# Rework of the kernel's start-up: pad fills, index, weight and bias loads, first-chunk gather indices, and the order of setup on each engine

A Trainium2 kernel in raw Bass, reviewed for correctness before it was run.

## The reference

~~~python
import numpy as np
import jax
import jax.numpy as jnp
def _softmax(x, axis=-1):
    return jax.nn.softmax(x, axis=axis)
def _gelu(x):
    return jax.nn.gelu(x, approximate=True)
def _silu(x):
    return jax.nn.silu(x)
def _sigmoid(x):
    return jax.nn.sigmoid(x)
def _layernorm(x, axis=-1, eps=1e-05):
    m = jnp.mean(x, axis=axis, keepdims=True)
    v = jnp.var(x, axis=axis, keepdims=True)
    return (x - m) / jnp.sqrt(v + eps)
def _scatter_add(tgt, idx, src, axis=0):
    return tgt.at[idx].add(src)
def _segment_sum(src, seg, n):
    return jax.ops.segment_sum(src, seg, n)
kernel_name = 'mk_gnn_preln_d1_gnn_r64_1d95f7'
def setup_inputs(seed: int=0):
    np.random.seed(seed)
    _w = jnp.asarray
    def _rec_inputs():
        import jax
        import jax.numpy as jnp
        _gk = jax.random.key(seed)
        x = -0.0009044 + 1 * jax.random.normal(jax.random.fold_in(_gk, 1), (100000, 32), jnp.float32)
        src = jax.random.randint(jax.random.fold_in(_gk, 2), (25000,), 0, 100000, jnp.int32)
        dst = jnp.minimum((100000 * jax.random.uniform(jax.random.fold_in(_gk, 3), (25000,)) ** 2.0).astype(jnp.int32), 99999)
        _o = jnp.argsort(dst, stable=True)
        src = src[_o]
        dst = dst[_o]
        edge_attr3_2x32 = -8.16379e-05 + 0.999858 * jax.random.normal(jax.random.fold_in(_gk, 12), (25000, 2, 32), jnp.float32)
        return (x, src, dst, edge_attr3_2x32)
    x, src, dst, edge_attr3_2x32 = _rec_inputs()
    def _L0_gnn_setup():
        import jax, jax.numpy as jnp
        import numpy as np
        N = 50000
        E = 25000
        H = 2
        F = 32
        IN = 32
        OUT = 32
        NEG_SLOPE = 0.2
        key = jax.random.key(seed)
        ks = jax.random.split(key, 11)
        s = 0.1
        return {'feat': jax.random.normal(ks[0], (N, IN), jnp.float32), 'r_feat': jax.random.normal(ks[1], (E, H, F), jnp.float32), 'src': jax.random.randint(ks[2], (E,), 0, N), 'dst': jax.random.randint(ks[3], (E,), 0, N), 'W1': jax.random.normal(ks[4], (IN, OUT), jnp.float32) * s, 'b1': jnp.zeros((OUT,), jnp.float32), 'W2s': jax.random.normal(ks[5], (IN, H * F), jnp.float32) * s, 'b2s': jnp.zeros((H * F,), jnp.float32), 'W2d': jax.random.normal(ks[6], (IN, H * F), jnp.float32) * s, 'b2d': jnp.zeros((H * F,), jnp.float32), 'attn': jax.random.normal(ks[7], (1, H, F), jnp.float32) * s}
    _L0_gnn_all = _L0_gnn_setup()
    _L0_gnn_in = {k: v for k, v in _L0_gnn_all.items() if k in ('W1', 'b1', 'W2s', 'b2s', 'W2d', 'b2d', 'attn')}
    del _L0_gnn_all
    return {'x': x, 'src': src, 'dst': dst, 'edge_attr3_2x32': edge_attr3_2x32, 'L0_gnn_W1': _L0_gnn_in['W1'], 'L0_gnn_b1': _L0_gnn_in['b1'], 'L0_gnn_W2s': _L0_gnn_in['W2s'], 'L0_gnn_b2s': _L0_gnn_in['b2s'], 'L0_gnn_W2d': _L0_gnn_in['W2d'], 'L0_gnn_b2d': _L0_gnn_in['b2d'], 'L0_gnn_attn': _L0_gnn_in['attn']}
def reference(x, src, dst, edge_attr3_2x32, L0_gnn_W1, L0_gnn_b1, L0_gnn_W2s, L0_gnn_b2s, L0_gnn_W2d, L0_gnn_b2d, L0_gnn_attn):
    import jax
    import jax.numpy as jnp
    def _L0_gnn_ref(feat, r_feat, src, dst, W1, b1, W2s, b2s, W2d, b2d, attn):
        import jax, jax.numpy as jnp
        import numpy as np
        N = 50000
        E = 25000
        H = 2
        F = 32
        IN = 32
        OUT = 32
        NEG_SLOPE = 0.2
        n = feat.shape[0]
        feat_src = (feat @ W2s + b2s).reshape(n, H, F)
        feat_dst = (feat @ W2d + b2d).reshape(n, H, F)
        en = feat_src[src]
        ev = feat_dst[dst]
        e = jax.nn.leaky_relu(en + ev, negative_slope=NEG_SLOPE)
        e = jnp.sum(e * attn, axis=-1, keepdims=True)
        m = jax.ops.segment_max(e, dst, num_segments=n)
        m = jnp.where(jnp.isfinite(m), m, 0.0)
        ee = jnp.exp(e - m[dst])
        denom = jax.ops.segment_sum(ee, dst, num_segments=n)
        alpha = ee / jnp.maximum(denom[dst], 1e-09)
        msg = jax.nn.softmax(en * r_feat * alpha, axis=-1)
        g_agg = jax.ops.segment_sum(msg, dst, num_segments=n)
        g_sum = jnp.sum(g_agg, axis=1)
        rst = (feat + g_sum) @ W1 + b1
        return rst
    h = jnp.maximum(_layernorm(x, axis=-1), 0.0)
    x = x + _L0_gnn_ref(h, edge_attr3_2x32, src, dst, L0_gnn_W1, L0_gnn_b1, L0_gnn_W2s, L0_gnn_b2s, L0_gnn_W2d, L0_gnn_b2d, L0_gnn_attn)
    return x
_drawn_inputs = setup_inputs
def setup_inputs(seed=0):
    import zlib
    import numpy as np
    out = dict(_drawn_inputs(seed))
    spreads = {'L0_gnn_b1': (0.0, 0.1), 'L0_gnn_b2s': (0.0, 0.8), 'L0_gnn_b2d': (0.0, 0.8)}
    factors = {'edge_attr3_2x32': 8.0, 'L0_gnn_W2s': 8.0, 'L0_gnn_W2d': 8.0, 'L0_gnn_attn': 8.0}
    for name, (base, spread) in spreads.items():
        noise = np.random.default_rng([zlib.crc32(name.encode()), seed]).standard_normal(out[name].shape)
        drawn = base * np.exp(spread * noise) if base else spread * noise
        out[name] = jnp.asarray(drawn.astype(out[name].dtype))
    for name, factor in factors.items():
        out[name] = (out[name] * factor).astype(out[name].dtype)
    return out
~~~

## The kernel before

This version passed the check below.

Parts that the change does not touch are left out, as marked.

~~~python
import concourse.bass as bass
from concourse import mybir
from contextlib import ExitStack
def gnn_kernel(nc, x, src, dst, edge_attr, W1, b1, W2s, b2s, W2d, b2d, attn, out):
    fp32, bf16, i32 = mybir.dt.float32, mybir.dt.bfloat16, mybir.dt.int32
    ALU, ACT, AX = mybir.AluOpType, mybir.ActivationFunctionType, mybir.AxisListType
    ds = bass.ds
    N, F = x.shape
    E, H, _ = edge_attr.shape
    HF = H * F
    P = 128
    G = P // F
    EPS, SLOPE = 1e-5, 0.2
    C = -(-E // P)
    LASTROW = E - (P - 1) * C
    CC = 28
    K = C // CC
    assert C == K * CC
    NOWHERE = 2 * N
    COLS = (16, 12)
    OFF = (0, 16)
    UNITS = tuple([(c, min(2 * G, n - c)) for c in range(0, n, 2 * G)] for n in COLS)
    UPC = sum(len(u) for u in UNITS)
    BIG = 1.5e38
    SP_ = 2500
    SN = E // SP_
    KEY = 1 << 15
    assert SN * SP_ == E and P * C < KEY
    PN = 125
    NN = N // PN
    PA = 112
    U = 4 * G
    MU = NN // U // K
    MU0 = NN // U - (K - 1) * MU
    MN, MN0 = MU * U, MU0 * U
    assert NN == MN0 + (K - 1) * MN and MU <= MU0 and N == PN * NN
    MS = 4
    x_n = x.rearrange("(p n) f -> p n f", p=PN)
    out_n = out.rearrange("(p n) f -> p n f", p=PN)
    BIAS_STEPS = 9
    WEIGHT_DMAS = 16 * (3 * G + 4 * 3 + 1)
    r_e = edge_attr.rearrange("e h f -> e (h f)")
    ctx = ExitStack()
    with ctx:
        def sb(name, shape, dt=fp32):
            return ctx.enter_context(nc.sbuf_tensor(name, shape, dt))
        def pb(name):
            return ctx.enter_context(nc.psum_tensor(name, [P, 512], fp32))
        def sem(name):
            return ctx.enter_context(nc.semaphore(name))
        ident = sb("ident", [P, P])
        w2s_blocks = sb("w2s_blocks", [P, G * HF])
        w2d_blocks = sb("w2d_blocks", [P, G * HF])
        w1_blocks = sb("w1_blocks", [P, G * F])
        ones = sb("ones", [P, P], bf16)
        BIAS = {"b2s": (0, G * HF), "b2sd": (G * HF, 2 * G * HF), "b1": (2 * G * HF, 2 * G * HF + G * F)}
        NB = 2 * G * HF + G * F
        PARTS = (0, 32, 64)
        bias = sb("bias", [P, NB])
        bias_rest = sb("bias_rest", [P, NB])
        b2d_row = sb("b2d_row", [P, G * HF])
        bias_parts = sb("bias_parts", [P, NB], bf16)
        bias_part = sb("bias_part", [P, 3, NB], bf16)
        attn_all = sb("attn_all", [P, HF])
        eps = sb("eps", [P, 1])
        src_idx = sb("src_idx", [P, C], i32)
        dst_ext = sb("dst_ext", [P, C + 2], i32)
        dst_f = sb("dst_f", [P, C + 2])
        idx_s = [sb(f"idx_s{b}", [P, COLS[b]], i32) for b in (0, 1)]
        idx_d = [sb(f"idx_d{b}", [P, COLS[b]], i32) for b in (0, 1)]
        cont = sb("cont", [P, C])
        cnext = sb("cnext", [P, C])
        last = sb("last", [P, C])
        head = sb("head", [P, C])
        tail = sb("tail", [P, C])
# ... lines 76 to 159 left out
        ps_s = pb("ps_s")
        ps_b = pb("ps_b")
        ps_tm = pb("ps_tm")
        ps_om = [pb(f"ps_om{j}") for j in (0, 1)]
        ps_row = pb("ps_row")
        src_sorted = nc.dram_tensor("src_sorted", [P * C, 1], i32, kind="Internal").ap()
        dst_sorted = nc.dram_tensor("dst_sorted", [P * C, 1], i32, kind="Internal").ap()
        attr_sorted = nc.dram_tensor("attr_sorted", [P * C, HF], fp32, kind="Internal").ap()
        s_zero = sem("s_zero")
        s_idx = sem("s_idx")
        s_w = sem("s_w")
        s_attr = sem("s_attr")
        s_ident = sem("s_ident")
        s_const = sem("s_const")
        s_load = [sem(f"s_load{h}") for h in (0, 1)]
        s_store = [sem(f"s_store{h}") for h in (0, 1)]
        s_flag0 = sem("s_flag0")
        s_downs = sem("s_downs")
        s_down = sem("s_down")
        s_flag = sem("s_flag")
        s_iota = sem("s_iota")
        s_others = sem("s_others")
        s_prep = sem("s_prep")
        s_differ = sem("s_differ")
        s_count = sem("s_count")
        s_piece = sem("s_piece")
        s_place = sem("s_place")
        s_col = sem("s_col")
        s_colscat = sem("s_colscat")
        s_go = sem("s_go")
        s_reload = sem("s_reload")
        s_setup = sem("s_setup")
        s_bias = sem("s_bias")
        s_whole = sem("s_whole")
        s_ends = sem("s_ends")
        s_rowt = sem("s_rowt")
        s_ring = sem("s_ring")
        s_begun = sem("s_begun")
        s_gather = [sem(f"s_gather{b}") for b in (0, 1)]
        s_kept = sem("s_kept")
        s_esum = sem("s_esum")
# ... lines 201 to 275 left out
        THIRD = ((1, 0), (0, COLS[1]))
# ... lines 277 to 283 left out
        def biased(which):
            c0, c1 = BIAS[which]
            return bias_parts[:, c0:c1]
        def unit_end(k, b):
            return UPC * k + unit_no[b, len(UNITS[b]) - 1] + 1
        block = ctx.enter_context(nc.Block())
        @block.sync
        def _(sp):
            sp.wait_ge(s_zero, 1)
            sp.dma_start(src_idx[0:P - 1, 0:C], src[0:(P - 1) * C].rearrange("(p c) -> p c", c=C)).then_inc(s_idx, 16)
            sp.dma_start(src_idx[P - 1:P, 0:LASTROW], src[(P - 1) * C:E].rearrange("(p c) -> p c", p=1)).then_inc(s_idx, 16)
            sp.dma_start(dst_ext[0:1, 1:C + 2], dst[0:C + 1].rearrange("(p c) -> p c", p=1)).then_inc(s_idx, 16)
            inner = bass.AP(tensor=dst.tensor, offset=dst.offset + C - 1, ap=[[C, P - 2], [1, C + 2]])
            sp.dma_start(dst_ext[1:P - 1, 0:C + 2], inner).then_inc(s_idx, 16)
            sp.dma_start(dst_ext[P - 1:P, 0:LASTROW + 1],
                         dst[(P - 1) * C - 1:E].rearrange("(p c) -> p c", p=1)).then_inc(s_idx, 16)
            def move(n0, u0, u1, out_of_x):
                for p0, p1 in ((0, PA), (PA, PN)):
                    here = xm[p0:p1, u0 * U:u1 * U, :]
                    if out_of_x:
                        sp.dma_start(here, x_n[p0:p1, ds(n0 + u0 * U, (u1 - u0) * U), :]).then_inc(s_load[u0 > 0], 16)
                    else:
                        sp.dma_start(out_n[p0:p1, ds(n0 + u0 * U, (u1 - u0) * U), :], here).then_inc(s_store[u0 > 0], 16)
            move(0, 0, MS, True)
            move(0, MS, MU0, True)
            sp.wait_ge(s_zero, 2)
            for p0, p1, c in ((0, PA, C), (PA, P - 1, C), (P - 1, P, LASTROW)):
                sp.dma_start(er[p0:p1, 0:c, :],
                             r_e[p0 * C:p0 * C + (p1 - p0 - 1) * C + c, :].rearrange("(p c) j -> p c j", c=c)
                             ).then_inc(s_attr, 16)
            def turn(m, n0, units, u_end, more=True):
                for h, (u0, u1) in enumerate(((0, MS), (MS, units))):
                    sp.wait_ge(s_done, u_end - units + u1)
                    move(n0, u0, u1, False)
                    if more:
                        sp.wait_ge(s_store[h], 32 * (m + 1))
                        move(n0 + units * U, u0, u1 if h == 0 else MU, True)
            turn(0, 0, MU0, MU0)
# ... lines 322 to 325 left out
        def _(pool):
            nc.gpsimd.memset(ident[:], 0.0).then_inc(s_ident, 1)
            pool.wait_ge(s_ident, 1)
            nc.gpsimd.affine_select(out=ident[:], in_=ident[:], compare_op=ALU.not_equal, fill=1.0, base=0,
                                    pattern=[[-1, P]], channel_multiplier=1).then_inc(s_ident, 1)
            pool.wait_ge(s_flag, 1)
            flag = pool.value_load(unsorted[0:1, 0:1], min_val=0, max_val=1)
            with pool.If(flag != 0):
                nc.gpsimd.iota(iota_i, pattern=[[1, C]], base=0, channel_multiplier=C).then_inc(s_iota, 1)
                nc.gpsimd.iota(iota_o, pattern=[[1, SP_]], base=0, channel_multiplier=0).then_inc(s_iota, 1)
                with pool.Fori(0, SN) as j:
                    nc.gpsimd.dma_start(others, dst[ds(j * SP_, SP_)].rearrange("(a c) -> a c", a=1).to_broadcast([P, SP_])
                                        ).then_inc(s_others, 16)
                    pool.wait_ge(s_piece, j + 1)
                    pool.sem_inc(s_go, 1)
                with pool.Fori(0, C) as c:
                    pool.wait_ge(s_col, 4 * c + 4)
                    pool.sem_inc(s_go, 1)
                    for sorted_, col in ((src_sorted, col_src[:]), (dst_sorted, col_dst[:]), (attr_sorted, col_attr[:])):
                        nc.gpsimd.indirect_dma_start(sorted_, bass.IndirectOffsetOnAxis(ap=col_place[:], axis=0), col, None,
                                                     bounds_check=P * C - 1, oob_is_err=False).then_inc(s_colscat, 16)
                pool.wait_ge(s_colscat, 3 * 16 * C)
                rows_of = lambda v, w: v.rearrange("(p c) w -> p (c w)", p=P)
                nc.gpsimd.dma_start(src_idx[:, 0:C], rows_of(src_sorted, 1)).then_inc(s_reload, 16)
                nc.gpsimd.dma_start(flat2(er), rows_of(attr_sorted, HF)).then_inc(s_reload, 16)
                one = lambda a, b: dst_sorted[a:b, :].rearrange("(p c) w -> p (c w)", p=1)
                nc.gpsimd.dma_start(dst_ext[0:1, 1:C + 2], one(0, C + 1)).then_inc(s_reload, 16)
                nc.gpsimd.dma_start(dst_ext[P - 1:P, 0:C + 1], one((P - 1) * C - 1, P * C)).then_inc(s_reload, 16)
                nc.gpsimd.dma_start(dst_ext[1:P - 1, 0:C + 2],
                                    bass.AP(tensor=dst_sorted.tensor, offset=dst_sorted.offset + C - 1, ap=[[C, P - 2], [1, C + 2]])
                                    ).then_inc(s_reload, 16)
            def gather(k):
                for b in (0, 1):
                    pool.wait_ge(s_ring, 2 * k + b + 1)
                    if later(k):
                        pool.wait_ge(s_ecent, 2 * k + b - 1)
                        pool.wait_ge(s_kept, 2 * k + b - 1)
                    pool.sem_inc(s_begun, 1)
                    for j in range(COLS[b]):
                        for side, idx in ((0, idx_s[b]), (1, idx_d[b])):
                            nc.gpsimd.indirect_dma_start(
                                xe[b][:, side, j, :], None, x,
                                bass.IndirectOffsetOnAxis(ap=idx[:, j:j + 1], axis=0)).then_inc(s_gather[b], 16)
            chunks(pool, gather)
            for h in (0, 1):
                pool.wait_ge(s_store[h], 32 * K)
            def scatter(k):
                for place3, (b, _) in enumerate(THIRD):
                    pool.wait_ge(s_scidx, 2 * k + place3 + 1)
                    pool.wait_ge(s_row, unit_end3(k, b))
                    pool.sem_inc(s_begun, 1)
                    for j in range(COLS[b]):
                        nc.gpsimd.indirect_dma_start(
                            out, bass.IndirectOffsetOnAxis(ap=ring[b][:, j:j + 1], axis=0),
                            rows[b][:, j, :], None, bounds_check=N - 1, oob_is_err=False).then_inc(s_scat[b], 16)
            chunks(pool, scatter)
            pool.wait_ge(s_fixs, 1)
            nc.gpsimd.indirect_dma_start(
                out, bass.IndirectOffsetOnAxis(ap=fix_idx[:], axis=0), fix_rows[:], None,
                bounds_check=N - 1, oob_is_err=False).then_inc(s_fixed, 16)
            for b in (0, 1):
                pool.wait_ge(s_scat[b], 16 * COLS[b] * K)
            pool.wait_ge(s_fixed, 16)
        @block.scalar
        def _(act):
            act.wait_ge(s_const, 1)
            for c in range(G):
                for dest, w in ((w2s_blocks, W2s), (w2d_blocks, W2d), (w1_blocks, W1)):
                    m = w.shape[1]
                    act.dma_start(dest[c * F:(c + 1) * F, c * m:(c + 1) * m], w).then_inc(s_w, 16)
            for p in PARTS:
                for dest, c0, v in ((bias, BIAS["b2s"][0], b2s), (bias, BIAS["b2sd"][0], b2s), (bias, BIAS["b1"][0], b1),
                                    (b2d_row, 0, b2d)):
                    m = v.shape[0]
                    act.dma_start(dest[p:p + 1, c0:c0 + G * m].rearrange("p (c m) -> p c m", m=m),
                                  v.rearrange("(a c m) -> a c m", a=1, c=1).to_broadcast([1, G, m])).then_inc(s_w, 16)
            act.dma_start(attn_all[:], attn.rearrange("a h f -> a (h f)").to_broadcast([P, HF])).then_inc(s_w, 16)
            def node_square(units, t):
                act.wait_ge(s_mcent, t)
                nc.scalar.activation(sqm[0:PN, 0:units * U, :], xcm[0:PN, 0:units * U, :], ACT.Square).then_inc(s_msq, 1)
            def node_sqrt(units, t):
                act.wait_ge(s_mvar, t)
                nc.scalar.activation(stdm[0:PN, 0:units * U], varm[0:PN, 0:units * U], ACT.Sqrt, scale=1.0 / F,
                                     bias=eps[0:PN, :]).then_inc(s_mstd, 1)
            def node_relu(units, u0):
                for j in units:
                    act.wait_ge(s_tm, u0 + j + 1)
                    if not isinstance(u0, int) or u0 + j - 1 > 0:
                        act.wait_ge(s_om, u0 + j - (j > 0))
                    nc.scalar.activation(htm[j % 2][:], ps_tm[:, 0:4 * PN], ACT.Relu).then_inc(s_htm, 1)
            def edge_relu(k, b, i):
                c, n = UNITS[b][i]
                q = UPC * k + unit_no[b, i]
                act.wait_ge(s_te, q + 1)
                if later(k) or unit_no[b, i] > 1:
                    act.wait_ge(s_b, q - 1)
                nc.scalar.activation(hte[unit_no[b, i] % 2][:, 0:n * 2 * F], ps_te[:, 0:n * 2 * F], ACT.Relu).then_inc(s_hte, 1)
            def edge_small(k, b, i):
                c, n = UNITS[b][i]
                q = UPC * k + unit_no[b, i]
                act.wait_ge(s_s, q + 1)
                if later(k) or unit_no[b, i]:
                    act.wait_ge(s_leak, q)
                nc.scalar.activation(small_s[:, 0:n * HF], ps_s[:, 0:n * HF], ACT.Copy,
                                     scale=SLOPE).then_inc(s_small, 1)
# ... lines 431 to 433 left out
            def chunk(k):
                for b in (0, 1):
                    t = 2 * k + b + 1
                    act.wait_ge(s_gather[b], 16 * 2 * COLS[b] * (k + 1))
                    nc.scalar.activation(base[:, ds(k * CC + OFF[b], COLS[b]), :], xe[b][:, 1, :, :],
                                         ACT.Copy).then_inc(s_kept, 1)
                    act.wait_ge(s_ecent, t)
                    nc.scalar.activation(sqe[b][:], xce[b][:], ACT.Square).then_inc(s_esq, 1)
# ... lines 442 to 456 left out
            chunks_and_last(act, chunk)
            act.wait_ge(s_less, 1)
            nc.scalar.activation(prob[:], prob[:], ACT.Exp).then_inc(s_exp, 1)
            def third(k):
                for place3, (b, off) in enumerate(THIRD):
                    t = 2 * k + place3 + 1
                    if later(k):
                        act.wait_ge(s_run, t - 2)
                    nc.scalar.activation(
                        cont_f[b][:, :, 1:COLS[b]],
                        cont[:, ds(k * CC + off + 1, COLS[b] - 1)].rearrange("p (a c) -> p a c", a=1).to_broadcast([P, F, COLS[b] - 1]),
                        ACT.Copy).then_inc(s_contf, 1)
                    act.wait_ge(s_z, t)
                    nc.scalar.activation(z[b], z[b], ACT.Exp).then_inc(s_ez, 1)
                    act.wait_ge(s_run, t)
                    nc.scalar.activation(run_t[b], run[b][:].rearrange("p f c -> p c f"), ACT.Copy).then_inc(s_runt, 1)
                    for i, (c, n) in enumerate(UNITS[b]):
                        q = UPC * k + unit_no3[b, i]
                        act.wait_ge(s_tu, q + 1)
                        if later(k) or unit_no3[b, i]:
                            act.wait_ge(s_ou, q)
                        nc.scalar.activation(ut[:, 0:n * F], ps_te[:, 0:n * F], ACT.Copy).then_inc(s_ut, 1)
            chunks(act, third)
        @block.tensor
        def _(pe):
            pe.wait_ge(s_downs, 1)
            nc.tensor.matmul(ps_row[0:1, 0:1], downs[:], ones_col[:], start=True, stop=True).then_inc(s_down, 1)
            pe.wait_ge(s_ident, 2)
            pe.wait_ge(s_w, WEIGHT_DMAS)
            pe.wait_ge(s_const, 2)
            pe.wait_ge(s_bias, BIAS_STEPS)
            def node_units(units, t, u0):
                pe.wait_ge(s_mnorm, t)
                def transposes(j):
                    if not isinstance(u0, int) or u0 + j > 0:
                        pe.wait_ge(s_htm, u0 + j)
                    for g in range(4):
                        a = j * U + g * G
                        m = nc.tensor.transpose(ps_tm[:, g * PN:(g + 1) * PN],
                                                xcm[0:PN, a:a + G, :].rearrange("p a f -> p (a f)"),
# ... lines 497 to 499 left out
                for j in units:
                    if j + 1 < len(units):
                        transposes(j + 1)
                    if not isinstance(u0, int) or u0 + j > 1:
                        pe.wait_ge(s_done, u0 + j - 1)
                    pe.wait_ge(s_htm, u0 + j + 1)
                    for g in range(4):
                        o = ps_om[j % 2][0:PN, g * P:(g + 1) * P]
                        nc.tensor.matmul(o, ones[:, 0:PN], biased("b1"), start=True, stop=False)
                        m = nc.tensor.matmul(o, htm[j % 2][:, g * PN:(g + 1) * PN], w1_blocks[:], start=False, stop=True)
                    m.then_inc(s_om, 1)
            pe.wait_ge(s_whole, 2)
            for w in (0, 1):
                m = nc.tensor.transpose(ps_row[0:F, w * P:(w + 1) * P], whole[:, w, :], ident[:])
            m.then_inc(s_rowt, 1)
            node_units(range(MU0), 1, 0)
            def edge_transposes(k, b, i):
                c, n = UNITS[b][i]
                q = UPC * k + unit_no[b, i]
                if later(k) or unit_no[b, i]:
                    pe.wait_ge(s_hte, q)
                for g in range(n // G):
                    for side in (0, 1):
                        m = nc.tensor.transpose(ps_te[:, (2 * g + side) * P:(2 * g + side + 1) * P],
                                                xce[b][:, side, c + g * G:c + (g + 1) * G, :].rearrange("p c f -> p (c f)"), ident[:])
                m.then_inc(s_te, 1)
            def chunk(k):
                for b in (0, 1):
                    pe.wait_ge(s_enorm, 2 * k + b + 1)
                    edge_transposes(k, b, 0)
                    for i, (c, n) in enumerate(UNITS[b]):
                        q = UPC * k + unit_no[b, i]
                        again = later(k) or unit_no[b, i]
                        if i + 1 < len(UNITS[b]):
                            edge_transposes(k, b, i + 1)
                        pe.wait_ge(s_hte, q + 1)
                        if again:
                            pe.wait_ge(s_leak, q)
                        ht = hte[unit_no[b, i] % 2]
                        hs = [ht[:, 2 * g * P:(2 * g + 1) * P] for g in range(n // G)]
                        hd = [ht[:, (2 * g + 1) * P:(2 * g + 2) * P] for g in range(n // G)]
                        def products(ps, m, which, factors):
# ... lines 542 to 546 left out
                            return last_mm
                        products(ps_s, HF, "b2sd", ((hs, w2s_blocks), (hd, w2d_blocks))).then_inc(s_s, 1)
                        if again:
                            pe.wait_ge(s_er, q)
                        products(ps_en, HF, "b2s", ((hs, w2s_blocks),)).then_inc(s_en, 1)
                        if again:
                            pe.wait_ge(s_base, q)
# ... lines 554 to 557 left out
            for r, (left, right) in enumerate(((left_max, right_max), (left_sum, right_sum))):
                pe.wait_ge(s_ends, 6 * r + 2)
                nc.tensor.transpose(ps_row[0:H, 0:P], fwd[:, :, C - 1], ident[:]).then_inc(s_rowt, 1)
                pe.wait_ge(s_ends, 6 * r + 4)
                nc.tensor.transpose(ps_en[0:H, 0:P], bwd[:, :, 0], ident[:]).then_inc(s_rowt, 1)
                pe.wait_ge(s_ends, 6 * r + 5)
                nc.tensor.transpose(ps_s[:, 0:H], left[0:H, 0:P], ident[0:H, 0:H])
                pe.wait_ge(s_ends, 6 * r + 6)
                nc.tensor.transpose(ps_s[:, H:2 * H], right[0:H, 1:P + 1], ident[0:H, 0:H]).then_inc(s_rowt, 1)
            def third(k):
                for place3, (b, _) in enumerate(THIRD):
                    pe.wait_ge(s_runt, 2 * k + place3 + 1)
                    for i, (c, n) in enumerate(UNITS[b]):
                        q = UPC * k + unit_no3[b, i]
                        again = later(k) or unit_no3[b, i]
                        if again:
                            pe.wait_ge(s_ut, q)
                        for g in range(n // G):
                            m = nc.tensor.transpose(ps_te[:, g * P:(g + 1) * P],
                                                    run_t[b][:, c + g * G:c + (g + 1) * G, :].rearrange("p c f -> p (c f)"),
                                                    ident[:])
                        m.then_inc(s_tu, 1)
                        pe.wait_ge(s_ut, q + 1)
                        if again:
                            pe.wait_ge(s_row, q)
                        for g in range(n // G):
                            m = nc.tensor.matmul(ps_b[:, g * G * F:(g + 1) * G * F], ut[:, g * P:(g + 1) * P],
                                                 w1_blocks[:], start=True, stop=True)
                        m.then_inc(s_ou, 1)
            chunks(pe, third)
            nc.tensor.transpose(ps_row[0:F, 0:P], run[0][:, :, COLS[0] - 1], ident[:]).then_inc(s_fixt, 1)
            pe.wait_ge(s_fix, 1)
            nc.tensor.transpose(ps_row[:, P:P + F], left_sum[:, 0:P], ident[0:F, 0:F]).then_inc(s_fixt, 1)
            pe.wait_ge(s_fix, 2)
            nc.tensor.transpose(ps_row[0:F, 2 * P:3 * P], fix_in[:], ident[:]).then_inc(s_fixt, 1)
            pe.wait_ge(s_fix, 3)
            nc.tensor.matmul(ps_row[:, 3 * P:3 * P + F], fix_t[:], w1_blocks[0:F, 0:F], start=True, stop=True).then_inc(s_fixt, 1)
        @block.vector
        def _(dve):
            V = nc.vector
            V.memset(src_idx[:], 0)
            V.memset(dst_ext[:], NOWHERE).then_inc(s_zero, 1)
            V.memset(ones_col[:], 1.0)
            V.memset(bias[:], 0.0)
            V.memset(b2d_row[:], 0.0)
            V.memset(bias_parts[:], 0.0)
            V.memset(w2s_blocks[:], 0.0)
            V.memset(w2d_blocks[:], 0.0)
            V.memset(w1_blocks[:], 0.0).then_inc(s_const, 1)
            V.memset(er[96:P, LASTROW:C, :], 0.0).then_inc(s_zero, 1)
            V.memset(eps[:], EPS)
            for b in (0, 1):
                V.memset(cont_f[b][:, :, 0:1], 0.0)
            V.memset(closed_sum[:], 0.0)
            V.memset(left_max[:, 0:1], -BIG)
            V.memset(left_sum[:, 0:1], 0.0)
            V.memset(right_max[:, P:P + 1], -BIG)
            V.memset(right_sum[:, P:P + 1], 0.0)
            V.memset(ones[:], 1.0).then_inc(s_const, 1)
            def indices(k, b):
                c = k * CC + OFF[b]
                V.tensor_copy(idx_s[b][:], src_idx[:, ds(c, COLS[b])])
                V.tensor_scalar(idx_d[b][:], dst_ext[:, ds(c + 1, COLS[b])], float(N - 1), None, ALU.min).then_inc(s_ring, 1)
            dve.wait_ge(s_idx, 16 * 5)
            V.tensor_tensor(down[:], dst_ext[:, 1:C + 1], dst_ext[:, 2:C + 2], ALU.is_gt).then_inc(s_flag0, 1)
            dve.wait_ge(s_flag0, 1)
            V.reduce_sum(downs[:], down[:], AX.X).then_inc(s_downs, 1)
            dve.wait_ge(s_down, 1)
            V.tensor_scalar(unsorted[:], ps_row[0:1, 0:1], 1.0, None, ALU.min).then_inc(s_flag, 1)
            dve.wait_ge(s_flag, 1)
            flag = dve.value_load(unsorted[0:1, 0:1], min_val=0, max_val=1)
            with dve.If(flag != 0):
                dve.wait_ge(s_attr, 48)
                dve.wait_ge(s_iota, 2)
                prep = (lambda: V.tensor_copy(own_no, iota_i),
                        lambda: V.tensor_copy(others_no, iota_o),
                        lambda: V.tensor_scalar(own_key, dst_ext[:, 1:C + 1], float(KEY), None, ALU.mult),
# ... lines 635 to 640 left out
                with V.Fori(0, SN) as j:
                    dve.wait_ge(s_others, 16 * j + 16)
                    V.tensor_scalar(others_key, others, float(KEY), None, ALU.mult).then_inc(s_prep, 1)
                    with V.Fori(0, C) as c:
                        dve.wait_ge(s_prep, len(prep) + 1 + 2 * j)
                        V.scalar_tensor_tensor(differ, others_key, own_key[:, ds(c, 1)], others_no,
                                               ALU.subtract, ALU.add).then_inc(s_differ, 1)
                        dve.wait_ge(s_differ, j * C + c + 1)
                        V.tensor_scalar(differ, differ, own_no[:, ds(c, 1)], None, ALU.is_lt, ALU.add,
                                        accum_out=smaller[:, ds(c, 1)]).then_inc(s_count, 1)
                        dve.wait_ge(s_count, j * C + c + 1)
                    V.tensor_tensor(place, place, smaller, ALU.add).then_inc(s_prep, 1)
                    dve.wait_ge(s_prep, len(prep) + 2 + 2 * j)
                    V.tensor_scalar(own_no, own_no, -float(SP_), None, ALU.add).then_inc(s_piece, 1)
                    dve.wait_ge(s_piece, j + 1)
                V.tensor_copy(place_i, place).then_inc(s_place, 1)
                dve.wait_ge(s_place, 1)
                with V.Fori(0, C) as c:
                    for to, of in ((col_place, place_i), (col_src, src_idx), (col_dst, dst_ext[:, 1:])):
                        V.tensor_copy(to[:], of[:, ds(c, 1)]).then_inc(s_col, 1)
                    V.tensor_copy(col_attr[:], er[:, ds(c, 1), :].rearrange("p a j -> p (a j)")).then_inc(s_col, 1)
                    dve.wait_ge(s_colscat, 48 * c + 48)
                dve.wait_ge(s_reload, 16 * 5)
            for b in (0, 1):
                indices(0, b)
            count = [0]
            def step(ins):
                count[0] += 1
                ins.then_inc(s_setup, 1)
                dve.wait_ge(s_setup, count[0])
            step(V.tensor_copy(dst_f[:], dst_ext[:, 0:C + 2]))
            here = dst_f[:, 1:C + 1]
            step(V.tensor_scalar(real[:], here, float(N), None, ALU.is_lt))
            step(V.tensor_tensor(cont[:], here, dst_f[:, 0:C], ALU.is_equal))
# ... lines 675 to 679 left out
            step(V.tensor_tensor_scan(tail[:, ::-1], cnext[:, ::-1], cnext[:, ::-1], 1.0, ALU.mult, ALU.mult))
            V.tensor_copy(whole[:, 0, :], head[:, C - 1:C].to_broadcast([P, F])).then_inc(s_whole, 1)
            V.tensor_copy(whole[:, 1, :], tail[:, 0:1].to_broadcast([P, F])).then_inc(s_whole, 1)
            step(V.tensor_scalar(reset[:], cont[:], -1.0, BIG, ALU.add, ALU.mult))
            step(V.tensor_scalar(reset_next[:], cnext[:], -1.0, BIG, ALU.add, ALU.mult))
# ... lines 685 to 693 left out
            def over(v, p, n):
                return v[0:p, 0:n].rearrange("p (a b) -> p a b", b=1).to_broadcast([p, n, F])
            def node_norm(units, t):
                n = units * U
                a, ac, sq = xm[0:PN, 0:n, :], xcm[0:PN, 0:n, :], sqm[0:PN, 0:n, :]
# ... lines 699 to 702 left out
                dve.wait_ge(s_msum, t)
                V.scalar_tensor_tensor(ac, over(summ, PN, n), -1.0 / F, a, ALU.mult, ALU.add).then_inc(s_mcent, 1)
                yield
                dve.wait_ge(s_msq, t)
                V.reduce_sum(varm[0:PN, 0:n], sq, AX.X).then_inc(s_mvar, 1)
                yield
                dve.wait_ge(s_mstd, t)
                V.reciprocal(rstdm[0:PN, 0:n], stdm[0:PN, 0:n]).then_inc(s_mrstd, 1)
                dve.wait_ge(s_mrstd, t)
                V.tensor_tensor(ac, ac, over(rstdm, PN, n), ALU.mult).then_inc(s_mnorm, 1)
                yield
            def node_add(j, u0):
                o = xm[0:PN, j * U:(j + 1) * U, :].rearrange("p a f -> p (a f)")
                dve.wait_ge(s_om, u0 + j + 1)
                V.tensor_tensor(o, ps_om[j % 2][0:PN, :], o, ALU.add).then_inc(s_done, 1)
            dve.wait_ge(s_w, WEIGHT_DMAS)
            steps = [0]
            def split(ins):
                steps[0] += 1
                ins.then_inc(s_bias, 1)
                dve.wait_ge(s_bias, steps[0])
            c0, c1 = BIAS["b2sd"]
            split(V.tensor_tensor(bias[:, c0:c1], bias[:, c0:c1], b2d_row[:], ALU.add))
            for i, of in ((0, bias), (1, bias_rest), (2, bias_rest)):
                split(V.tensor_copy(bias_part[:, i, :], of[:]))
                if i < 2:
                    split(V.tensor_tensor(bias_rest[:], of[:], bias_part[:, i, :], ALU.subtract))
            for i, p in enumerate(PARTS):
                split(V.tensor_copy(bias_parts[p:p + 1, :], bias_part[p:p + 1, i, :]))
            assert steps[0] == BIAS_STEPS
            dve.wait_ge(s_rowt, 1)
            step(V.tensor_copy(whole_row[:].rearrange("f w p -> f (w p)"), ps_row[0:F, 0:2 * P]))
            step(V.tensor_scalar(reset_row[:], whole_row[:], -1.0, BIG, ALU.add, ALU.mult))
            for _ in node_norm(MU0, 1):
                pass
            for j in range(MU0):
                node_add(j, 0)
            dve.wait_ge(s_attr, 48)
            def edge_norm(k, b):
                t, n = 2 * k + b + 1, COLS[b]
                a = xe[b][:].rearrange("p s c f -> p (s c) f")
                ac = xce[b][:].rearrange("p s c f -> p (s c) f")
                sq = sqe[b][:].rearrange("p s c f -> p (s c) f")
                dve.wait_ge(s_gather[b], 16 * 2 * n * (k + 1))
                if not is_last(k):
                    indices(k + 1, b)
                V.reduce_sum(sume[:, 0:2 * n], a, AX.X).then_inc(s_esum, 1)
                dve.wait_ge(s_esum, t)
                V.scalar_tensor_tensor(ac, over(sume, P, 2 * n), -1.0 / F, a, ALU.mult, ALU.add).then_inc(s_ecent, 1)
                yield
                dve.wait_ge(s_esq, t)
                V.reduce_sum(vare[:, 0:2 * n], sq, AX.X).then_inc(s_evar, 1)
                yield
                dve.wait_ge(s_estd, t)
                V.reciprocal(rstde[:, 0:2 * n], stde[:, 0:2 * n]).then_inc(s_erstd, 1)
                dve.wait_ge(s_erstd, t)
                V.tensor_tensor(ac, ac, over(rstde, P, 2 * n), ALU.mult).then_inc(s_enorm, 1)
                yield
            def edge_unit(k, b, i):
# ... lines 762 to 769 left out
                V.tensor_tensor(flat(er[:, cols, :]), ps_en[:, 0:m * HF], flat(er[:, cols, :]),
                                ALU.mult).then_inc(s_er, 1)
                dve.wait_ge(s_b, q + 1)
                dve.wait_ge(s_kept, 2 * k + b + 1)
                V.tensor_tensor(flat(base[:, cols, :]), ps_b[:, 0:m * F], flat(base[:, cols, :]), ALU.add).then_inc(s_base, 1)
            def edge_score(k, b):
                t, n = 2 * k + b + 1, COLS[b]
# ... lines 777 to 779 left out
                V.tensor_tensor(leak[b][:], leak[b][:], attn_all[:].rearrange("p (a j) -> p a j", a=1).to_broadcast([P, n, HF]),
                                ALU.mult).then_inc(s_watt, 1)
                V.reduce_max(mxe[:, 0:H * n], rr, AX.X).then_inc(s_mx, 1)
                dve.wait_ge(s_watt, t)
# ... lines 784 to 905 left out
_INS = ["x", "src", "dst", "edge_attr3_2x32", "L0_gnn_W1", "L0_gnn_b1", "L0_gnn_W2s", "L0_gnn_b2s",
        "L0_gnn_W2d", "L0_gnn_b2d", "L0_gnn_attn"]
def kernel(**inputs):
# ... lines 909 to 914 left out
    for name in _INS:
        a = _np.ascontiguousarray(inputs[name])
        arrays[f"in_{name}_dram"] = a
        args.append(nc.dram_tensor(f"in_{name}_dram", a.shape, _mybir.dt.from_np(a.dtype), kind="ExternalInput").ap())
    shape = inputs["x"].shape
    out = nc.dram_tensor("out_0_dram", shape, _mybir.dt.float32, kind="ExternalOutput").ap()
# ... lines 921 to 924 left out
~~~

## The change

The change shortens the path to the first gather and the first matmul. The 25 small weight and bias DMAs become seven wide ones that broadcast from DRAM. ScalarE then copies the weights into the block-diagonal matrices. Only the padding of `src_idx` and `dst_ext` is filled instead of whole buffers, and the `src` loads and the `er` fill move to ScalarE. The first chunk's gather indices are computed before the sortedness test and redone only if the edges had to be sorted, while the bias split now sits between two stages of the first node norm.

~~~diff
--- before.py
+++ after.py
@@ -37,9 +37,9 @@
     MS = 4
     x_n = x.rearrange("(p n) f -> p n f", p=PN)
     out_n = out.rearrange("(p n) f -> p n f", p=PN)
     BIAS_STEPS = 9
-    WEIGHT_DMAS = 16 * (3 * G + 4 * 3 + 1)
+    WEIGHT_DMAS = 16 * 7
     r_e = edge_attr.rearrange("e h f -> e (h f)")
     ctx = ExitStack()
     with ctx:
         def sb(name, shape, dt=fp32):
@@ -51,8 +51,9 @@
         ident = sb("ident", [P, P])
         w2s_blocks = sb("w2s_blocks", [P, G * HF])
         w2d_blocks = sb("w2d_blocks", [P, G * HF])
         w1_blocks = sb("w1_blocks", [P, G * F])
+        w_all = [sb(f"w_all{i}", [P, w.shape[1]]) for i, w in enumerate((W2s, W2d, W1))]
         ones = sb("ones", [P, P], bf16)
         BIAS = {"b2s": (0, G * HF), "b2sd": (G * HF, 2 * G * HF), "b1": (2 * G * HF, 2 * G * HF + G * F)}
         NB = 2 * G * HF + G * F
         PARTS = (0, 32, 64)
@@ -62,8 +63,9 @@
         bias_parts = sb("bias_parts", [P, NB], bf16)
         bias_part = sb("bias_part", [P, 3, NB], bf16)
         attn_all = sb("attn_all", [P, HF])
         eps = sb("eps", [P, 1])
+        zeros = sb("zeros", [P, HF])
         src_idx = sb("src_idx", [P, C], i32)
         dst_ext = sb("dst_ext", [P, C + 2], i32)
         dst_f = sb("dst_f", [P, C + 2])
         idx_s = [sb(f"idx_s{b}", [P, COLS[b]], i32) for b in (0, 1)]
@@ -165,13 +167,15 @@
         src_sorted = nc.dram_tensor("src_sorted", [P * C, 1], i32, kind="Internal").ap()
         dst_sorted = nc.dram_tensor("dst_sorted", [P * C, 1], i32, kind="Internal").ap()
         attr_sorted = nc.dram_tensor("attr_sorted", [P * C, HF], fp32, kind="Internal").ap()
         s_zero = sem("s_zero")
+        s_pads = sem("s_pads")
         s_idx = sem("s_idx")
         s_w = sem("s_w")
         s_attr = sem("s_attr")
         s_ident = sem("s_ident")
         s_const = sem("s_const")
+        s_blocks = sem("s_blocks")
         s_load = [sem(f"s_load{h}") for h in (0, 1)]
         s_store = [sem(f"s_store{h}") for h in (0, 1)]
         s_flag0 = sem("s_flag0")
         s_downs = sem("s_downs")
@@ -187,8 +191,9 @@
         s_col = sem("s_col")
         s_colscat = sem("s_colscat")
         s_go = sem("s_go")
         s_reload = sem("s_reload")
+        s_again = sem("s_again")
         s_setup = sem("s_setup")
         s_bias = sem("s_bias")
         s_whole = sem("s_whole")
         s_ends = sem("s_ends")
@@ -289,10 +294,8 @@
         block = ctx.enter_context(nc.Block())
         @block.sync
         def _(sp):
             sp.wait_ge(s_zero, 1)
-            sp.dma_start(src_idx[0:P - 1, 0:C], src[0:(P - 1) * C].rearrange("(p c) -> p c", c=C)).then_inc(s_idx, 16)
-            sp.dma_start(src_idx[P - 1:P, 0:LASTROW], src[(P - 1) * C:E].rearrange("(p c) -> p c", p=1)).then_inc(s_idx, 16)
             sp.dma_start(dst_ext[0:1, 1:C + 2], dst[0:C + 1].rearrange("(p c) -> p c", p=1)).then_inc(s_idx, 16)
             inner = bass.AP(tensor=dst.tensor, offset=dst.offset + C - 1, ap=[[C, P - 2], [1, C + 2]])
             sp.dma_start(dst_ext[1:P - 1, 0:C + 2], inner).then_inc(s_idx, 16)
             sp.dma_start(dst_ext[P - 1:P, 0:LASTROW + 1],
@@ -305,9 +308,9 @@
                     else:
                         sp.dma_start(out_n[p0:p1, ds(n0 + u0 * U, (u1 - u0) * U), :], here).then_inc(s_store[u0 > 0], 16)
             move(0, 0, MS, True)
             move(0, MS, MU0, True)
-            sp.wait_ge(s_zero, 2)
+            sp.wait_ge(s_pads, 1)
             for p0, p1, c in ((0, PA, C), (PA, P - 1, C), (P - 1, P, LASTROW)):
                 sp.dma_start(er[p0:p1, 0:c, :],
                              r_e[p0 * C:p0 * C + (p1 - p0 - 1) * C + c, :].rearrange("(p c) j -> p c j", c=c)
                              ).then_inc(s_attr, 16)
@@ -353,8 +356,9 @@
                 nc.gpsimd.dma_start(dst_ext[P - 1:P, 0:C + 1], one((P - 1) * C - 1, P * C)).then_inc(s_reload, 16)
                 nc.gpsimd.dma_start(dst_ext[1:P - 1, 0:C + 2],
                                     bass.AP(tensor=dst_sorted.tensor, offset=dst_sorted.offset + C - 1, ap=[[C, P - 2], [1, C + 2]])
                                     ).then_inc(s_reload, 16)
+                pool.wait_ge(s_again, 2)
             def gather(k):
                 for b in (0, 1):
                     pool.wait_ge(s_ring, 2 * k + b + 1)
                     if later(k):
@@ -387,20 +391,29 @@
                 pool.wait_ge(s_scat[b], 16 * COLS[b] * K)
             pool.wait_ge(s_fixed, 16)
         @block.scalar
         def _(act):
+            act.wait_ge(s_zero, 1)
+            act.dma_start(src_idx[0:P - 1, 0:C], src[0:(P - 1) * C].rearrange("(p c) -> p c", c=C)).then_inc(s_idx, 16)
+            act.dma_start(src_idx[P - 1:P, 0:LASTROW], src[(P - 1) * C:E].rearrange("(p c) -> p c", p=1)).then_inc(s_idx, 16)
+            act.wait_ge(s_zero, 2)
+            nc.scalar.activation(er[96:P, LASTROW:C, :], zeros[96:P, :].rearrange("p (a j) -> p a j", a=1
+                                                                                ).to_broadcast([P - 96, C - LASTROW, HF]),
+                                 ACT.Copy).then_inc(s_pads, 1)
+            for dest, w in zip(w_all, (W2s, W2d, W1)):
+                act.dma_start(dest[:], bass.AP(tensor=w.tensor, offset=w.offset, ap=[[0, G], [w.shape[1], F], [1, w.shape[1]]])
+                              ).then_inc(s_w, 16)
+            for dest, v in ((bias[:, 0:G * HF], b2s), (b2d_row[:], b2d), (bias[:, 2 * G * HF:NB], b1)):
+                m = v.shape[0]
+                act.dma_start(dest, bass.AP(tensor=v.tensor, offset=v.offset, ap=[[0, P], [0, G], [1, m]])).then_inc(s_w, 16)
+            act.dma_start(attn_all[:], attn.rearrange("a h f -> a (h f)").to_broadcast([P, HF])).then_inc(s_w, 16)
             act.wait_ge(s_const, 1)
-            for c in range(G):
-                for dest, w in ((w2s_blocks, W2s), (w2d_blocks, W2d), (w1_blocks, W1)):
-                    m = w.shape[1]
-                    act.dma_start(dest[c * F:(c + 1) * F, c * m:(c + 1) * m], w).then_inc(s_w, 16)
-            for p in PARTS:
-                for dest, c0, v in ((bias, BIAS["b2s"][0], b2s), (bias, BIAS["b2sd"][0], b2s), (bias, BIAS["b1"][0], b1),
-                                    (b2d_row, 0, b2d)):
-                    m = v.shape[0]
-                    act.dma_start(dest[p:p + 1, c0:c0 + G * m].rearrange("p (c m) -> p c m", m=m),
-                                  v.rearrange("(a c m) -> a c m", a=1, c=1).to_broadcast([1, G, m])).then_inc(s_w, 16)
-            act.dma_start(attn_all[:], attn.rearrange("a h f -> a (h f)").to_broadcast([P, HF])).then_inc(s_w, 16)
+            act.wait_ge(s_w, WEIGHT_DMAS)
+            for dest, w in zip((w2s_blocks, w2d_blocks, w1_blocks), w_all):
+                m = w.shape[1]
+                for c in range(G):
+                    nc.scalar.activation(dest[c * F:(c + 1) * F, c * m:(c + 1) * m], w[c * F:(c + 1) * F, :], ACT.Copy
+                                         ).then_inc(s_blocks, 1)
             def node_square(units, t):
                 act.wait_ge(s_mcent, t)
                 nc.scalar.activation(sqm[0:PN, 0:units * U, :], xcm[0:PN, 0:units * U, :], ACT.Square).then_inc(s_msq, 1)
             def node_sqrt(units, t):
@@ -481,11 +494,8 @@
         def _(pe):
             pe.wait_ge(s_downs, 1)
             nc.tensor.matmul(ps_row[0:1, 0:1], downs[:], ones_col[:], start=True, stop=True).then_inc(s_down, 1)
             pe.wait_ge(s_ident, 2)
-            pe.wait_ge(s_w, WEIGHT_DMAS)
-            pe.wait_ge(s_const, 2)
-            pe.wait_ge(s_bias, BIAS_STEPS)
             def node_units(units, t, u0):
                 pe.wait_ge(s_mnorm, t)
                 def transposes(j):
                     if not isinstance(u0, int) or u0 + j > 0:
@@ -511,8 +521,11 @@
             pe.wait_ge(s_whole, 2)
             for w in (0, 1):
                 m = nc.tensor.transpose(ps_row[0:F, w * P:(w + 1) * P], whole[:, w, :], ident[:])
             m.then_inc(s_rowt, 1)
+            pe.wait_ge(s_blocks, 3 * G)
+            pe.wait_ge(s_const, 2)
+            pe.wait_ge(s_bias, BIAS_STEPS)
             node_units(range(MU0), 1, 0)
             def edge_transposes(k, b, i):
                 c, n = UNITS[b][i]
                 q = UPC * k + unit_no[b, i]
@@ -594,19 +607,18 @@
             nc.tensor.matmul(ps_row[:, 3 * P:3 * P + F], fix_t[:], w1_blocks[0:F, 0:F], start=True, stop=True).then_inc(s_fixt, 1)
         @block.vector
         def _(dve):
             V = nc.vector
-            V.memset(src_idx[:], 0)
-            V.memset(dst_ext[:], NOWHERE).then_inc(s_zero, 1)
+            V.memset(src_idx[96:P, LASTROW:C], 0)
+            V.memset(dst_ext[0:1, 0:1], NOWHERE)
+            V.memset(dst_ext[96:P, LASTROW:C + 2], NOWHERE).then_inc(s_zero, 1)
+            V.memset(zeros[:], 0.0).then_inc(s_zero, 1)
             V.memset(ones_col[:], 1.0)
-            V.memset(bias[:], 0.0)
-            V.memset(b2d_row[:], 0.0)
-            V.memset(bias_parts[:], 0.0)
+            V.memset(eps[:], EPS)
             V.memset(w2s_blocks[:], 0.0)
             V.memset(w2d_blocks[:], 0.0)
             V.memset(w1_blocks[:], 0.0).then_inc(s_const, 1)
-            V.memset(er[96:P, LASTROW:C, :], 0.0).then_inc(s_zero, 1)
-            V.memset(eps[:], EPS)
+            V.memset(bias_parts[:], 0.0)
             for b in (0, 1):
                 V.memset(cont_f[b][:, :, 0:1], 0.0)
             V.memset(closed_sum[:], 0.0)
             V.memset(left_max[:, 0:1], -BIG)
@@ -616,13 +628,15 @@
             V.memset(ones[:], 1.0).then_inc(s_const, 1)
             def indices(k, b):
                 c = k * CC + OFF[b]
                 V.tensor_copy(idx_s[b][:], src_idx[:, ds(c, COLS[b])])
-                V.tensor_scalar(idx_d[b][:], dst_ext[:, ds(c + 1, COLS[b])], float(N - 1), None, ALU.min).then_inc(s_ring, 1)
+                return V.tensor_scalar(idx_d[b][:], dst_ext[:, ds(c + 1, COLS[b])], float(N - 1), None, ALU.min)
             dve.wait_ge(s_idx, 16 * 5)
             V.tensor_tensor(down[:], dst_ext[:, 1:C + 1], dst_ext[:, 2:C + 2], ALU.is_gt).then_inc(s_flag0, 1)
             dve.wait_ge(s_flag0, 1)
             V.reduce_sum(downs[:], down[:], AX.X).then_inc(s_downs, 1)
+            for b in (0, 1):
+                indices(0, b).then_inc(s_ring, 1)
             dve.wait_ge(s_down, 1)
             V.tensor_scalar(unsorted[:], ps_row[0:1, 0:1], 1.0, None, ALU.min).then_inc(s_flag, 1)
             dve.wait_ge(s_flag, 1)
             flag = dve.value_load(unsorted[0:1, 0:1], min_val=0, max_val=1)
@@ -660,10 +674,10 @@
                         V.tensor_copy(to[:], of[:, ds(c, 1)]).then_inc(s_col, 1)
                     V.tensor_copy(col_attr[:], er[:, ds(c, 1), :].rearrange("p a j -> p (a j)")).then_inc(s_col, 1)
                     dve.wait_ge(s_colscat, 48 * c + 48)
                 dve.wait_ge(s_reload, 16 * 5)
-            for b in (0, 1):
-                indices(0, b)
+                for b in (0, 1):
+                    indices(0, b).then_inc(s_again, 1)
             count = [0]
             def step(ins):
                 count[0] += 1
                 ins.then_inc(s_setup, 1)
@@ -714,27 +728,30 @@
             def node_add(j, u0):
                 o = xm[0:PN, j * U:(j + 1) * U, :].rearrange("p a f -> p (a f)")
                 dve.wait_ge(s_om, u0 + j + 1)
                 V.tensor_tensor(o, ps_om[j % 2][0:PN, :], o, ALU.add).then_inc(s_done, 1)
-            dve.wait_ge(s_w, WEIGHT_DMAS)
             steps = [0]
             def split(ins):
                 steps[0] += 1
                 ins.then_inc(s_bias, 1)
                 dve.wait_ge(s_bias, steps[0])
+            dve.wait_ge(s_rowt, 1)
+            step(V.tensor_copy(whole_row[:].rearrange("f w p -> f (w p)"), ps_row[0:F, 0:2 * P]))
+            step(V.tensor_scalar(reset_row[:], whole_row[:], -1.0, BIG, ALU.add, ALU.mult))
+            nodes = node_norm(MU0, 1)
+            next(nodes)
+            next(nodes)
+            dve.wait_ge(s_w, WEIGHT_DMAS)
             c0, c1 = BIAS["b2sd"]
-            split(V.tensor_tensor(bias[:, c0:c1], bias[:, c0:c1], b2d_row[:], ALU.add))
+            split(V.tensor_tensor(bias[:, c0:c1], bias[:, 0:c0], b2d_row[:], ALU.add))
             for i, of in ((0, bias), (1, bias_rest), (2, bias_rest)):
                 split(V.tensor_copy(bias_part[:, i, :], of[:]))
                 if i < 2:
                     split(V.tensor_tensor(bias_rest[:], of[:], bias_part[:, i, :], ALU.subtract))
             for i, p in enumerate(PARTS):
                 split(V.tensor_copy(bias_parts[p:p + 1, :], bias_part[p:p + 1, i, :]))
             assert steps[0] == BIAS_STEPS
-            dve.wait_ge(s_rowt, 1)
-            step(V.tensor_copy(whole_row[:].rearrange("f w p -> f (w p)"), ps_row[0:F, 0:2 * P]))
-            step(V.tensor_scalar(reset_row[:], whole_row[:], -1.0, BIG, ALU.add, ALU.mult))
-            for _ in node_norm(MU0, 1):
+            for _ in nodes:
                 pass
             for j in range(MU0):
                 node_add(j, 0)
             dve.wait_ge(s_attr, 48)
@@ -744,9 +761,9 @@
                 ac = xce[b][:].rearrange("p s c f -> p (s c) f")
                 sq = sqe[b][:].rearrange("p s c f -> p (s c) f")
                 dve.wait_ge(s_gather[b], 16 * 2 * n * (k + 1))
                 if not is_last(k):
-                    indices(k + 1, b)
+                    indices(k + 1, b).then_inc(s_ring, 1)
                 V.reduce_sum(sume[:, 0:2 * n], a, AX.X).then_inc(s_esum, 1)
                 dve.wait_ge(s_esum, t)
                 V.scalar_tensor_tensor(ac, over(sume, P, 2 * n), -1.0 / F, a, ALU.mult, ALU.add).then_inc(s_ecent, 1)
                 yield
~~~

## The check

The check is the build for the chip, then a run in the instruction-level simulator with its race detector on. The run must end, and the outputs must be finite and agree with the reference within bounds. The ways it can end:

A. it passes
B. a data race: two accesses to the same memory (SBUF, PSUM or DRAM) that nothing orders, a PSUM bank conflict among them
C. a semaphore race: a wait that different increments can meet, or an increment or clear that is not ordered with a wait and can change what the wait sees
D. deadlock or hang: instructions wait on each other for ever, whether the build finds the cycle, the simulator stops, or the run times out
E. NaN or inf turns up in an output or on the way
F. wrong values: finite, but they differ from the reference by more than the check allows
G. a read of memory that was never written or still holds another tile's data, or an access out of bounds
H. the build refuses the kernel: no space, an operand or instruction that the hardware rules do not allow, or a check of the builder such as low-precision accumulation
I. the chip stops the program with an error

## The review, before the run

Constants used: C=196, LASTROW=108, K=7, G=4, F=32, HF=64, NB=640.

**Pads replacing whole memsets (uninitialised reads).**
- `src_idx` rows 0..126 are fully loaded. Row 127 gets columns 0:108 by DMA and 108:196 from `V.memset(src_idx[96:P, LASTROW:C], 0)`.
- `dst_ext` [0,0] is set, and row 0 gets 1:198. Rows 1..126 get 0:198, the last address read being 24892, below 25000. Row 127 gets 0:109 by DMA and 108:198 by memset.
- The memsets overlap DMA rows 96..126. Both queues issue those DMAs only after `wait_ge(s_zero, 1)`, which sits on the last of the three in-order DVE memsets, as before. No hole and no race.

**`er` pad.** ScalarE reads `zeros` after `s_zero` 2 and writes a [32, 88, 64] block. It raises `s_pads`, and sync waits for that before the three `s_attr` loads. DVE waits `s_attr` 48. The chain is closed.

**`s_idx`.** Two increments of 16 come from the ACT queue and three from SP. The only visible wait is for the total of 80, so completion order does not matter.

**`s_w` and `s_blocks`.**
- Three weights, three biases and `attn` make 7×16 = 112 = `WEIGHT_DMAS`. ACT and DVE both wait for the full total.
- ACT waits `s_const` 1, raised on the memset of `w1_blocks`, the last of the three block memsets, before it writes the diagonals.
- There are 12 copies, and PE waits `s_blocks` for 3*G = 12. Each copy keeps its partitions, with starts 0/32/64/96.

**Bias.**
- Columns 0:256 and 512:640 come by DMA on all partitions. DVE writes 256:512 from `bias[:, 0:c0]` plus `b2d_row`, so dropping the memsets leaves nothing unwritten.
- Only rows 0, 32 and 64 reach `bias_parts`, whose zero fill precedes `s_const` 2; PE waits for that.
- Split steps are 1+5+3 = 9 = `BIAS_STEPS`.

**First gather indices.**
- `indices(0, b)` runs after the `s_idx` wait, and `s_ring` still rises by one per half-chunk.
- Pool passes `s_flag` before any gather. If the edges were unsorted it also waits `s_again` 2, raised after DVE's reload wait of 80. The recomputed values are therefore the ones gathered.
- Here `dst` arrives sorted, so the branch is skipped. The refactored `indices` has its increment re-attached in `edge_norm`.

**Deadlock.**
- PE now does the `whole` transposes with only `s_downs`, `s_ident` and `s_whole` behind it. It raises `s_rowt` 1 before waiting for blocks, constants and bias.
- DVE raises `s_whole` in setup, takes `s_rowt`, then runs two stages of `node_norm`. The third stage needs ACT's `s_msq`; ACT needs only `s_const` and `s_w` before it. DVE then does the split and finishes the generator.
- No cycle appears. The order of `step` calls, and so the `s_setup` values, is unchanged.

**PSUM.** DVE reads `ps_row[0:1, 0:1]` before raising `s_whole`, and PE's next write to that bank waits for it. After `s_rowt`, PE's next output is `ps_tm`.

**Numerics.** ScalarE's Copy with unit scale moves fp32 weights; the kernel already trusts it with `base`. `eps` is set before `s_const` 1.

**Least trust: the new DMAs' access patterns.**
- The destination `dest[:]` is [128, m] while the source is `[[0, G], [w.shape[1], F], [1, w.shape[1]]]`, that is [4, 32, m]. The `b2s` and `b2d` loads pair [128, 256] with [128, 4, 64].
- Element counts agree (128·64 and 128·256), and row-major order gives partition c*32+f the row f of W. That is what the block copies need.
- The Trainium skill's "DMA: Bandwidth & Descriptors" chooses the engine count from each side's own slowest dimension, so the sides need not be split alike. The SBUF side keeps its partitions in dim 0. A builder that insisted on equal shapes would refuse it; the earlier loads shown all matched shapes.

**Space.** The new tiles take 640+256 = 896 bytes per partition. The hidden allocations look large, so a small risk remains.

Chances: A 78%, B 4%, C 1%, D 2%, E 1%, F 3%, G 2%, H 8%, I 1%.

Forecast: A

## The result

The version passed the check.

## An earlier try

An earlier version of this change deadlocked:

~~~text
DeadlockException: Deadlock detected!
simulate(): machine quiescent with 12 timeline(s) still parked — deadlock:
  core 0 I-1164: parked on SemWait { wait: SyncWait { sync_type: semaphore, id: 129, ant_name: Some("s_bias"), wait_mode: sem_ge_imm, wait_value: Some(9), wait_reg: None }, receive_overhead_ns: 12 }
  core 0 I-2096: parked on SemWait { wait: SyncWait { sync_type: semaphore, id: 132, ant_name: Some("s_rowt"), wait_mode: sem_ge_imm, wait_value: Some(1), wait_reg: None }, receive_overhead_ns: 7 }
  core 0 I-2098: parked on DeviceAcquire { device: Engine { engine: DVE, component: WAIT_STAGE }, role: OTHER, parts: DeviceParts { mask: 65535, mode: 0 } }
  core 0 I-2101: parked on DeviceAcquire { device: Engine { engine: DVE, component: WAIT_STAGE }, role: OTHER, parts: DeviceParts { mask: 65535, mode: 0 } }
  core 0 I-2891: parked on DeviceAcquire { device: Engine { engine: Activation, component: WAIT_STAGE }, role: OTHER, parts: DeviceParts { mask: 65535, mode: 0 } }
  core 0 I-406: parked on SemWait { wait: SyncWait { sync_type: semaphore, id: 133, ant_name: Some("s_ring"), wait_mode: sem_ge_reg, wait_value: None, wait_reg: Some("Pool_tmp_402") }, receive_overhead_ns: 8 }
[cut]
~~~

From that version to this one:

~~~diff
--- before.py
+++ after.py
@@ -489,21 +489,18 @@
                         if later(k) or unit_no3[b, i]:
                             act.wait_ge(s_ou, q)
                         nc.scalar.activation(ut[:, 0:n * F], ps_te[:, 0:n * F], ACT.Copy).then_inc(s_ut, 1)
             chunks(act, third)
         @block.tensor
         def _(pe):
             pe.wait_ge(s_downs, 1)
             nc.tensor.matmul(ps_row[0:1, 0:1], downs[:], ones_col[:], start=True, stop=True).then_inc(s_down, 1)
             pe.wait_ge(s_ident, 2)
-            pe.wait_ge(s_blocks, 3 * G)
-            pe.wait_ge(s_const, 2)
-            pe.wait_ge(s_bias, BIAS_STEPS)
             def node_units(units, t, u0):
                 pe.wait_ge(s_mnorm, t)
                 def transposes(j):
                     if not isinstance(u0, int) or u0 + j > 0:
                         pe.wait_ge(s_htm, u0 + j)
                     for g in range(4):
                         a = j * U + g * G
                         m = nc.tensor.transpose(ps_tm[:, g * PN:(g + 1) * PN],
                                                 xcm[0:PN, a:a + G, :].rearrange("p a f -> p (a f)"),
@@ -519,18 +516,21 @@
                     for g in range(4):
                         o = ps_om[j % 2][0:PN, g * P:(g + 1) * P]
                         nc.tensor.matmul(o, ones[:, 0:PN], biased("b1"), start=True, stop=False)
                         m = nc.tensor.matmul(o, htm[j % 2][:, g * PN:(g + 1) * PN], w1_blocks[:], start=False, stop=True)
                     m.then_inc(s_om, 1)
             pe.wait_ge(s_whole, 2)
             for w in (0, 1):
                 m = nc.tensor.transpose(ps_row[0:F, w * P:(w + 1) * P], whole[:, w, :], ident[:])
             m.then_inc(s_rowt, 1)
+            pe.wait_ge(s_blocks, 3 * G)
+            pe.wait_ge(s_const, 2)
+            pe.wait_ge(s_bias, BIAS_STEPS)
             node_units(range(MU0), 1, 0)
             def edge_transposes(k, b, i):
                 c, n = UNITS[b][i]
                 q = UPC * k + unit_no[b, i]
                 if later(k) or unit_no[b, i]:
                     pe.wait_ge(s_hte, q)
                 for g in range(n // G):
                     for side in (0, 1):
                         m = nc.tensor.transpose(ps_te[:, (2 * g + side) * P:(2 * g + side + 1) * P],
~~~

## Which parts matter

Each of these was run through the same check:

- the change without its part at lines 309 to 402 (from `sp.wait_ge(s_zero, 2)`) of the kernel before: deadlocked ("DeadlockException: Deadlock detected! / simulate(): machine quiescent with 21 timeline(s) still parked — deadlock: /   core 0 I-1158: parked on DeviceAcquire { device: Engine { engine: PE, component: WAIT_STAGE }, role: OTHER, parts: DeviceParts { mask: 65535, mode: 0 } }")
- the change without its part at lines 485 to 608 (from `pe.wait_ge(s_w, WEIGHT_DMAS)`) of the kernel before: read memory that it had not written, or went out of bounds ("RuntimeError: Attempt to read data for sbuf tensor zeros (id: 21) accessed memory that's uninitialized")

## Why

**The PE/DVE order decided between the earlier try and this version.** In the earlier try, PE's `pe.wait_ge(s_bias, BIAS_STEPS)` stood above the two `whole` transposes, and `m.then_inc(s_rowt, 1)` came after them. On DVE, `dve.wait_ge(s_rowt, 1)` stood above the `split` calls, which are what raise `s_bias`.

PE was the waiter for `s_bias` 9, held by DVE. DVE was the waiter for `s_rowt` 1, held by PE. The dump shows both: I-1164 on `s_bias` with value 9 and I-2096 on `s_rowt` with value 1. The Pool wait on `s_ring` fits as a consequence, since DVE raises later `s_ring` counts in `edge_norm`, which it never reached.

The kernel before had the same PE order without a cycle. There DVE ran the split first and only then executed `dve.wait_ge(s_rowt, 1)`. Moving the split below that wait required PE's wait on `s_bias` to move below its raise of `s_rowt` too. The step from the earlier try to this version shown above moves only three PE waits, on `s_blocks`, `s_const` and `s_bias`, below `m.then_inc(s_rowt, 1)`, and this version passes.

**The pad of `er` is a three-engine chain.** DVE runs `V.memset(zeros[:], 0.0).then_inc(s_zero, 1)`. ACT waits `act.wait_ge(s_zero, 2)`, copies `zeros` into `er` and raises `s_pads`. Sync waits `sp.wait_ge(s_pads, 1)` before the `er` loads.

The run without lines 485 to 608 keeps the old DVE memsets. Those raise `s_zero` to 2 without filling `zeros`, and the simulator reported a read of uninitialised `zeros`. That run also kept the old PE order, but it stopped on `zeros`, so it says nothing about the order.

**The `s_idx` count is 5×16 = 80 over two queues.** Sync issues three loads and ACT two. In the run without lines 309 to 402, the `src` loads were gone from sync and not yet present on ACT. That leaves 48 against `dve.wait_ge(s_idx, 16 * 5)`, so `s_downs` is never raised and PE stays at its first wait. The run deadlocked. The printed line shows only a parked PE instruction, so `s_idx` as the first cause is counted from the code.

**Weights and biases.** Seven loads give `WEIGHT_DMAS = 16 * 7`, that is 112. Twelve ACT copies meet `pe.wait_ge(s_blocks, 3 * G)`, and `act.wait_ge(s_const, 1)` puts the block memsets before the copies. The split makes 1+5+3 = 9 steps. Reading `bias[:, 0:c0]` instead of `bias[:, c0:c1]` is needed because columns 256:512 are no longer loaded. The old read would have met unwritten memory (not run).

The pass also shows that the builder accepts a [128, m] destination against a [4, 32, m] source, and that the outputs computed from those loads are within the check's bounds.

**What stays open.** `dst` arrives sorted, so the recomputed indices and `pool.wait_ge(s_again, 2)` are not run. By reading, Pool cannot gather before DVE has raised `s_again` twice after the reload. The evidence does not test the remaining hunks one by one.

## On a chip

The three pad memsets share one `s_zero` increment, on the last of them, so the DMAs rely on DVE's in-order completion for the first two. The Trainium skill's "VectorE: DVE Perf Modes" says the flush after each VectorE op is not a data-visibility fence, and no chip run is shown. The branch for unsorted edges was not exercised, so a simulator pass says nothing about it on a chip either.

## The review in hindsight

The forecast was right, and the deciding step was the deadlock paragraph: PE "raises `s_rowt` 1 before waiting for blocks, constants and bias". That is exactly the order that separates this version from the deadlocked try. The review checked it against DVE's new sequence of `s_rowt`, two norm stages and then the split.

The review also closed the `zeros` chain and the `s_idx` total of 80, the two places where the runs with a part left out are explained by the code. Its note that the sorted `dst` skips the branch marks correctly what the run cannot test.

A small flaw and one remark. "ACT needs only `s_const` and `s_w` before it" omits ACT's two earlier waits on `s_zero` and its wait on `s_mcent`. They are harmless, because DVE raises `s_zero` among its first memsets, before any wait of its own, and `s_mcent` in the second norm stage, before the split and its wait on `s_msq`. The least trust went to the differing DMA shapes, with 8% on a build refusal. That was a fair doubt from the code printed, and the pass settles it. The deadlock route, at 2%, is one that a small slip opens: the PE order of the earlier try did.

## What to carry to other kernels

When work moves past a wait on one engine, list what that work raises and find every engine that waits for it. Then check that the raise of the semaphore now waited on does not come behind one of those engines' waits, directly or through another engine, as `s_rowt` came behind `s_bias` in the earlier try. When a fill or load moves to another engine, follow the source's own initialisation and recount the total that the consumer waits for. A semaphore can reach the right count without the buffer having been written, as `s_zero` did in the run where `zeros` was never filled.
